# A change to a kernel

A Trainium2 kernel in Tile for eight cores. Each change is traced through the code before it is run; then its result is given, and at the end why.

## The inputs

From the reference program:

~~~python
kernel_name = 'mk_seq_preln_d1_jaxref_r8_9670b2'
~~~

The reference program's inputs, by name, type and shape, before any split over the cores:

~~~text
L0_attn_x: bfloat16 [16, 256, 128]
L0_attn_Wq: bfloat16 [128, 128]
L0_attn_Wk: bfloat16 [128, 128]
L0_attn_Wv: bfloat16 [128, 128]
L0_attn_Wo: bfloat16 [128, 128]
L0_ffn_Wqkv: bfloat16 [6, 128, 3072]
L0_ffn_q_scale: bfloat16 [6, 64]
L0_ffn_k_scale: bfloat16 [6, 64]
L0_ffn_Wo: bfloat16 [6, 1024, 128]
L0_ffn_ln_g: bfloat16 [6, 128]
L0_ffn_ln_b: bfloat16 [6, 128]
L0_ffn_W1: bfloat16 [6, 128, 682]
L0_ffn_b1: bfloat16 [6, 682]
L0_ffn_W2: bfloat16 [6, 341, 128]
L0_ffn_b2: bfloat16 [6, 128]
~~~

## The kernel

This version passes the check below.

~~~python
import contextlib
import math
import ml_dtypes
import numpy as np
from concourse import bass, mybir
from concourse.alu_op_type import AluOpType as Alu
F32 = mybir.dt.float32
BF = mybir.dt.bfloat16
Act = mybir.ActivationFunctionType
AX = mybir.AxisListType
DEPTH = 6
NEG = -1.0e30
def input_shard_spec():
    return {"L0_attn_x": (("core_a", "core_b", "hbm"), None, None)}
def _consts():
    cols = {}
    parts = []
    def add(name, arr):
        a = np.zeros((128, arr.shape[1]), np.float32)
        a[: arr.shape[0]] = arr
        o = sum(p.shape[1] for p in parts)
        cols[name] = (o, arr.shape[1])
        parts.append(a)
    add("ident", np.eye(128))
    add("ones", np.full((128, 128), 1.0 / 128))
    add("center", np.eye(128) - 1.0 / 128)
    p = np.arange(128)
    add("tri", np.where(p[None, :] > p[:, None], NEG, 0))
    E = np.zeros((128, 8, 128))
    for c in range(8):
        for half in range(2):
            E[half * 64:(half + 1) * 64, c, 2 * c + half] = 1
    add("E", E.reshape(128, 1024))
    pm = np.zeros((128, 128))
    pm[p, p ^ 32] = 1
    add("perm", pm)
    m = np.zeros((128, 2, 4, 2, 32), np.float32)
    a = p % 32
    b = np.arange(32)
    m[:, :, :, 0, :] = np.where(b[None, :] < a[:, None], NEG, 0)[:, None, None]
    m[:, :, :, 1, :] = np.where(b[None, :] > a[:, None], NEG, 0)[:, None, None]
    m[:32, 0, :, 0, :] = NEG
    add("lmask", m.reshape(128, 512))
    return np.concatenate(parts, 1).astype(ml_dtypes.bfloat16), cols
def _rope():
    half = np.arange(0, 64, 2, dtype=np.float64)
    inv = 1.0 / 10000.0 ** (half / 64)
    t = np.arange(256, dtype=np.float64)
    fr = t[:, None] * inv[None, :]
    base = (half + 0.4 * 64) / (1.4 * 64)
    power = (t - 128) / 16
    sc = base[None, :] ** power[:, None]
    cos, sin = np.cos(fr), np.sin(fr)
    out = np.zeros((128, 4, 256), np.float32)
    for which in range(2):
        s = sc if which == 0 else 1.0 / sc
        C = np.concatenate([cos * s, cos * s], 1).T
        S = np.concatenate([sin * s, -sin * s], 1).T
        out[:64, 2 * which] = C
        out[64:, 2 * which] = C
        out[:64, 2 * which + 1] = S
        out[64:, 2 * which + 1] = S
    return out.reshape(128, 1024)
def kernel(tc, ins, outs):
    with contextlib.ExitStack() as es:
        _Kernel(tc, ins, outs, es).run()
CH = [(0, 128), (128, 256), (341, 469), (469, 597), (256, 341), (597, 682)]
LNS = 65536.0
class _Kernel:
    def __init__(self, tc, ins, outs, es):
        self.tc, self.nc, self.ins, self.out = tc, tc.nc, ins, outs[0]
        self.cst = es.enter_context(tc.sbuf_pool(name="cst", bufs=1))
        self.wp = es.enter_context(tc.sbuf_pool(name="wp", bufs=2))
        self.dr = es.enter_context(tc.tile_pool(name="dr", bufs=2, space=bass.MemoryType.DRAM))
        self.ps = es.enter_context(tc.psum_pool(name="ps", bufs=3))
        self.wks = contextlib.ExitStack()
        self.wk = self.wks.enter_context(tc.sbuf_pool(name="wk", bufs=2))
        self.W = {}
        self.cur = 0
        self.last_tab = None
        self.tail = [False, False]
    def bank(self, tag, name, dt=F32):
        bufs = {"u": 3, "s": 3, "o": 2}[tag]
        return self.ps.tile([128, 512 if dt == F32 else 1024], dt, name="%s_%d" % (name, self.cur), tag="ps_" + tag, bufs=bufs)
    def tab_op(self, ins):
        if self.last_tab is not None:
            self.tc.add_manual_dep(ins.ins, self.last_tab.ins.name, mybir.DependencyInfo(
                mybir.DependencyClass.NoSync, mybir.DependencyReason.DATA), reason="table order")
        self.last_tab = ins
        return ins
    def act(self, *a, **k):
        return self.tab_op(self.nc.scalar.activation(*a, **k))
    def C(self, name, rows=128):
        o, n = self.cc[name]
        return self.cb[:rows, o:o + n]
    def pc(self, i, l):
        return self.pcol[:, i, l:l + 1]
    def setup(self):
        nc, ins, cst = self.nc, self.ins, self.cst
        cb_np, self.cc = _consts()
        cdram = nc.inline_tensor(cb_np, name="cbf")
        rdram = nc.inline_tensor(_rope(), name="rope")
        self.tab_op(nc.scalar.preload_act_table_set("natural_log_exp_and_others"))
        self.xrow = cst.tile([128, 2, 2, 128], BF, name="xrow")
        self.cb = cst.tile([128, cb_np.shape[1]], BF, name="cb")
        self.w0 = cst.tile([128, 4, 128], BF, name="w0")
        nc.sync.dma_start(self.xrow[:, 0], ins["L0_attn_x"][0, :, :].rearrange("(p i) d -> p i d", i=2))
        nc.scalar.dma_start(self.cb[:, 0:512], cdram[:, 0:512])
        for i, n in enumerate(["Wq", "Wk", "Wv", "Wo"]):
            (nc.sync if i % 2 else nc.scalar).dma_start(self.w0[:, i, :], ins["L0_attn_" + n][:, :])
        nc.sync.dma_start(self.xrow[:, 1], ins["L0_attn_x"][1, :, :].rearrange("(p i) d -> p i d", i=2))
        nc.sync.dma_start(self.cb[:, 512:], cdram[:, 512:])
        prow = cst.tile([6, 64 + 64 + 128 + 128 + 682 + 128], BF, name="prow")
        off = 0
        poff = {}
        for key, src, n in (("qs", "L0_ffn_q_scale", 64), ("ks", "L0_ffn_k_scale", 64), ("g", "L0_ffn_ln_g", 128),
                            ("b", "L0_ffn_ln_b", 128), ("b1", "L0_ffn_b1", 682), ("b2", "L0_ffn_b2", 128)):
            poff[key] = off
            nc.gpsimd.dma_start(prow[:, off:off + n], ins[src][:, :])
            off += n
        self.prow, self.poff = prow, poff
        self.rope = cst.tile([128, 2, 2, 256], F32, name="rope")
        self.load_layer(0)
        nc.sync.dma_start(self.rope[:], rdram[:, :].rearrange("p (a b c) -> p a b c", a=2, b=2))
        self.load_layer(1)
        self.epsb = cst.tile([128, 1], F32, name="epsb")
        nc.vector.memset(self.epsb[:], 1e-5)
        self.kb = cst.tile([16, 1], F32, name="kb")
        nc.vector.memset(self.kb[:], 0.5 * math.log(LNS))
        nc.vector.memset(self.kb[0:8, :], 0.5 * math.log(LNS) + math.log(8.0))
        self.xs = {}
        for b in range(2):
            for k in range(2):
                t = cst.tile([128, 256], BF, name="xs%d%d" % (b, k))
                nc.vector.memset(t[64:128, 0:1], 0.0)
                self.xs[b, k] = t
        self.x1 = [cst.tile([128, 256], F32, name="x1_%d" % b) for b in range(2)]
        self.sres = [cst.tile([128, 256], F32, name="sres%d" % b) for b in range(2)]
        self.mine = cst.tile([128, 2, 256], BF, name="mine")
        self.w0T = cst.tile([128, 4, 128], BF, name="w0T")
        self.w0p = cst.tile([128, 2, 16, 32], BF, name="w0p")
        nc.vector.memset(self.w0p[:], 0.0)
    def params(self):
        nc = self.nc
        pst = self.bank("s", "pst")
        self.pcol = self.cst.tile([128, 11, 6], F32, name="pcol")
        self.lnb = self.cst.tile([128, 6], BF, name="lnb")
        specs = [(i, h, k, 0, 64) for i, k in enumerate(("qs", "ks")) for h in (0, 64)]
        specs += [(2, 0, "g", 0, 128), (3, 0, "b", 0, 128), (4, 0, "b2", 0, 128)]
        specs += [(5 + i, 0, "b1", a, b) for i, (a, b) in enumerate(CH)]
        for i, o, k, a, b in specs:
            nc.tensor.matmul(pst[o:o + b - a, i * 6:i * 6 + 6], self.prow[:, self.poff[k] + a:self.poff[k] + b],
                             self.ident[:6, :6], start=True, stop=True)
        nc.vector.tensor_copy(self.pcol[:, 0:9, :], pst[:, 0:54].rearrange("p (a b) -> p a b", b=6))
        nc.vector.tensor_copy(self.pcol[:85, 9:11, :], pst[:85, 54:66].rearrange("p (a b) -> p a b", b=6))
        nc.vector.tensor_copy(self.lnb[:], self.pcol[:, 3, :])
    def load_layer(self, l):
        if l >= DEPTH:
            return
        nc, wp, ins = self.nc, self.wp, self.ins
        w = {}
        w["qkv"] = wp.tile([128, 3072], BF, name="qkv")
        nc.sync.dma_start(w["qkv"][:], ins["L0_ffn_Wqkv"][l, :, :])
        w["o"] = wp.tile([128, 8, 128], BF, name="wo")
        src = ins["L0_ffn_Wo"][l, :, :].rearrange("(g j d) n -> j d g n", g=4, j=4)
        for j in range(4):
            half, k = j // 2, j % 2
            nc.sync.dma_start(w["o"][half * 64:half * 64 + 64, k * 4:k * 4 + 4, :], src[j])
        w["1"] = wp.tile([128, 682], BF, name="w1")
        nc.sync.dma_start(w["1"][:], ins["L0_ffn_W1"][l, :, :])
        w["2"] = wp.tile([128, 3, 128], BF, name="w2")
        nc.sync.dma_start(w["2"][:, 0:2, :], ins["L0_ffn_W2"][l, 0:256, :].rearrange("(c p) n -> p c n", p=128))
        nc.sync.dma_start(w["2"][:85, 2, :], ins["L0_ffn_W2"][l, 256:341, :])
        self.W[l] = w
    def prep_layer(self, l, eng):
        if l >= DEPTH:
            return
        nc, wp, w = self.nc, self.wp, self.W[l]
        w["tab"] = wp.tile([128, 2, 2, 256], BF, name="tab", bufs=2)
        for i in (1, 0):
            eng.tensor_scalar(w["tab"][:, i], self.rope[:, i], self.pc(i, l), None, Alu.mult)
        w["1g"] = wp.tile([128, 682], BF, name="w1g", bufs=2)
        eng.tensor_scalar(w["1g"][:], w["1"][:], self.pc(2, l), None, Alu.mult)
        pb = self.bank("s", "pb")
        for i, (a, b) in enumerate(CH):
            nc.tensor.matmul(pb[:b - a, i:i + 1], w["1"][:, a:b], self.lnb[:, l:l + 1], start=True, stop=True)
        w["bias"] = wp.tile([128, 6], F32, name="bias")
        nc.vector.tensor_tensor(w["bias"][:, 0:4], pb[:, 0:4], self.pcol[:, 5:9, l], Alu.add)
        nc.vector.tensor_tensor(w["bias"][:85, 4:6], pb[:85, 4:6], self.pcol[:85, 9:11, l], Alu.add)
    def layernorm(self, b, src_b, src_sub, out_dt):
        nc, wk = self.nc, self.wk
        pm = self.bank("s", "pm")
        if out_dt == BF:
            nc.tensor.matmul(pm[:, 0:256], self.center, src_b, start=True, stop=True)
            xc = pm[:, 0:256]
        else:
            nc.tensor.matmul(pm[:, 0:256], self.ones, src_b, start=True, stop=True)
            xc = wk.tile([128, 256], out_dt, name="xc%d" % b)
            nc.vector.tensor_tensor(xc[:], src_sub, pm[:, 0:256], Alu.subtract)
        sq = wk.tile([128, 256], BF, name="lnsq%d" % b)
        nc.scalar.activation(sq[:], xc[:], Act.Square)
        pv = self.bank("s", "pvar")
        nc.tensor.matmul(pv[:, 0:256], self.ones, sq[:], start=True, stop=True)
        ve = wk.tile([128, 256], F32, name="ve%d" % b)
        self.act(ve[:], pv[:, 0:256], Act.Ln, bias=self.epsb[:])
        rs = wk.tile([128, 256], out_dt, name="rs%s%d" % ("f" if out_dt == F32 else "b", b))
        self.act(rs[:], ve[:], Act.Exp, scale=-0.5)
        return xc, rs
    def shift(self, b, k):
        nc, xs, s = self.nc, self.xs[b, k], self.sres[b]
        nc.vector.tensor_copy(xs[0:64, :], s[0:64, :])
        nc.vector.tensor_copy(xs[64:128, 1:256], s[64:128, 0:255])
        return xs
    def w0_prep(self):
        nc = self.nc
        pw = self.bank("s", "pw", BF)
        for i in range(4):
            nc.tensor.transpose(pw[:, i * 128:(i + 1) * 128], self.w0[:, i, :], self.ident)
        nc.vector.tensor_copy(self.w0T[:], pw[:, 0:512].rearrange("p (a b) -> p a b", a=4))
        nc.vector.tensor_copy(self.w0p[:, :, :, 0:8], self.w0T[:, 0:2, :].rearrange("p a (h d) -> p a h d", d=8))
    def first(self, b):
        nc, wk, ident = self.nc, self.wk, self.ident
        pxt = self.bank("s", "pxt", BF)
        for i in range(2):
            nc.tensor.transpose(pxt[:, i * 128:(i + 1) * 128], self.xrow[:, b, i, :], ident)
        x0 = wk.tile([128, 256], F32, name="x0_%d" % b, bufs=1)
        xb0 = wk.tile([128, 256], BF, name="xb0_%d" % b, bufs=1)
        pv_ = pxt[:, 0:256].rearrange("p (i q) -> p q i", i=2)
        nc.vector.tensor_copy(xb0[:].rearrange("p (q i) -> p q i", i=2), pv_)
        nc.scalar.copy(x0[:].rearrange("p (q i) -> p q i", i=2), pv_)
        yield 1.0
        xc, rs = self.layernorm(b, xb0[:], x0[:], BF)
        xn = wk.tile([128, 256], BF, name="xn0_%d" % b, bufs=1)
        nc.vector.tensor_tensor(xn[:], xc[:], rs[:], Alu.mult)
        yield 1.5
        if b == 0:
            self.w0_prep()
        qkT = wk.tile([128, 2, 4, 256], BF, name="qkT%d" % b, bufs=1, tag="kt%d" % b)
        for g2 in range(2):
            for which in range(2):
                pq = self.bank("u", "pq")
                for k in range(2):
                    g = g2 * 2 + k
                    nc.tensor.matmul(pq[:, k * 256:(k + 1) * 256],
                                     self.w0p[:, which, 4 * g:4 * g + 4, :].rearrange("p a b -> p (a b)"), xn[:],
                                     start=True, stop=True)
                dst = qkT[:, which, 2 * g2:2 * g2 + 2, :].rearrange("p a b -> p (a b)")
                if which == 0:
                    nc.scalar.activation(dst, pq[:], Act.Copy, scale=1.0 / math.sqrt(8.0))
                else:
                    nc.vector.tensor_copy(dst, pq[:])
            yield 1.0
        v9 = wk.tile([128, 2, 16, 9], BF, name="v9_%d" % b, bufs=1)
        nc.gpsimd.memset(v9[:], 1.0)
        pvv = self.bank("u", "pvv")
        for t in range(2):
            nc.tensor.matmul(pvv[:, t * 128:(t + 1) * 128], xn[:, t * 128:(t + 1) * 128], self.w0T[:, 2, :],
                             start=True, stop=True)
        nc.vector.tensor_copy(v9[:, :, :, 0:8], pvv[:, 0:256].rearrange("p (t h d) -> p t h d", t=2, d=8))
        yield 0.5
        po = self.bank("o", "po0")
        nmx = wk.tile([128, 16, 3], F32, name="nmx%d" % b, bufs=1)
        nm1 = wk.tile([128, 16], F32, name="nm1_%d" % b, bufs=1)
        S, P = {}, {}
        def scores(h):
            s = S[h] = self.bank("u", "s0")
            g, j = h // 4, h % 4
            r = slice(32 * j, 32 * j + 8)
            tri2 = self.C("tri").unsqueeze(1).to_broadcast([128, 2, 128])
            nc.tensor.matmul(s[:, 0:512].rearrange("p (a b) -> p a b", b=256)[:, :, 0:128], self.ident, tri2, start=True,
                             stop=False, skip_group_check=True)
            nc.tensor.matmul(s[:, 0:128], qkT[r, 0, g, 0:128], qkT[r, 1, g, 0:128], start=False, stop=False,
                             skip_group_check=True)
            nc.tensor.matmul(s[:, 128:384], qkT[r, 0, g, 128:256], qkT[r, 1, g, 0:256], start=False, stop=True,
                             skip_group_check=True)
            nc.vector.tensor_reduce(nmx[:, h, :], s[:, 0:384].rearrange("p (a b) -> p a b", a=3), AX.X, Alu.max,
                                    negate=True)
            nc.vector.tensor_tensor(nm1[:, h:h + 1], nmx[:, h, 1:2], nmx[:, h, 2:3], Alu.min)
        def soft(h):
            if h % 2 == 0:
                P[h // 2] = wk.tile([128, 1024], BF, name="P0_%d" % b, tag="P%d" % b)[:, 0:768].rearrange("p (a b) -> p a b", a=2)
            p = P[h // 2]
            s = S.pop(h)
            self.act(p[:, h % 2, 0:128], s[:, 0:128], Act.Exp, bias=nmx[:, h, 0:1])
            self.act(p[:, h % 2, 128:384], s[:, 128:384], Act.Exp, bias=nm1[:, h:h + 1])
        def pv(hp):
            p = P.pop(hp)
            ptp = self.bank("s", "ptp", BF)
            for i in range(6):
                nc.tensor.transpose(ptp[:, i * 128:(i + 1) * 128], p[:, i // 3, (i % 3) * 128:(i % 3 + 1) * 128],
                                    ident)
            pt = wk.tile([128, 1280], BF, name="pt0_%d" % b, tag="PT%d" % b)[:, 0:768].rearrange("p (a b) -> p a b", a=2)
            dst = pt.rearrange("p a b -> p (a b)")
            if hp % 3 == 2:
                nc.scalar.copy(dst, ptp[:, 0:768])
            else:
                nc.vector.tensor_copy(dst, ptp[:, 0:768])
            for k in range(2):
                h = 2 * hp + k
                o0 = po[:, h * 9:h * 9 + 9]
                o1 = po[:, 144 + h * 9:144 + h * 9 + 9]
                nc.tensor.matmul(o0, pt[:, k, 0:128], v9[:, 0, h, :], start=True, stop=True)
                nc.tensor.matmul(o1, pt[:, k, 128:256], v9[:, 0, h, :], start=True, stop=False)
                nc.tensor.matmul(o1, pt[:, k, 256:384], v9[:, 1, h, :], start=False, stop=True)
        for h in range(16 + 4):
            if h < 16:
                scores(h)
            if 2 <= h < 18:
                soft(h - 2)
            if h >= 4 and h % 2 == 0 and h - 4 < 16:
                pv((h - 4) // 2)
            yield 1.0
        aT = wk.tile([128, 256], BF, name="aT%d" % b, bufs=1)
        pat = self.bank("s", "pat", BF)
        rd = wk.tile([128, 2, 16], F32, name="rd0_%d" % b, bufs=1)
        pov = po[:, 0:288].rearrange("p (t h d) -> p t h d", t=2, d=9)
        nc.vector.reciprocal(rd[:], pov[:, :, :, 8])
        ar = wk.tile([128, 2, 16, 8], BF, name="ar0_%d" % b, bufs=1)
        for t in range(2):
            nc.vector.tensor_tensor(ar[:, t], pov[:, t, :, 0:8], rd[:, t].unsqueeze(2).to_broadcast([128, 16, 8]),
                                    Alu.mult)
            nc.tensor.transpose(pat[:, t * 128:(t + 1) * 128], ar[:, t].rearrange("p h d -> p (h d)"), ident)
        nc.vector.tensor_copy(aT[:], pat[:, 0:256])
        yield 1.0
        py0 = self.bank("s", "py0")
        nc.tensor.matmul(py0[:, 0:256], self.w0T[:, 3, :], aT[:], start=True, stop=True)
        x1 = self.x1[b]
        nc.vector.tensor_tensor(x1[:], x0[:], py0[:, 0:256], Alu.add)
        nc.vector.tensor_copy(xb0[:], x1[:])
        yield 1.0
        xc, rs = self.layernorm(b, xb0[:], x1[:], F32)
        nc.vector.tensor_tensor(self.sres[b][:], xc[:], rs[:], Alu.mult)
        yield 1.0
    def layer(self, b, l):
        nc, wk, ident, w = self.nc, self.wk, self.ident, self.W[l]
        qkv, tab = w["qkv"], w["tab"]
        xs = self.shift(b, 0)
        yield 0.5
        kt = wk.tile([128, 8, 256], BF, name="kt%d" % b, bufs=1, tag="kt%d" % b)
        qt = wk.tile([128, 8, 256], BF, name="qt%d" % b, bufs=1)
        raws, sqs, rbs = {}, {}, {}
        def raw(which, c2):
            gp = c2 // 2
            if gp not in sqs:
                sqs[gp] = wk.tile([128, 2, 4, 256], BF, name="sq%d" % b, bufs=1)
            p = self.bank("u", "pA")
            for k in range(2):
                base = 1024 * which + (2 * c2 + k) * 128
                nc.tensor.matmul(p[:, k * 256:(k + 1) * 256], qkv[:, base:base + 128], xs[:], start=True, stop=True)
            a = raws[which, c2] = wk.tile([128, 2, 256], BF, name="a%d" % b, bufs=8)
            nc.scalar.copy(a[:].rearrange("p a b -> p (a b)"), p[:])
            sq = sqs[gp][:, which, 2 * (c2 % 2):2 * (c2 % 2) + 2, :]
            nc.scalar.activation(sq.rearrange("p a b -> p (a b)"), p[:], Act.Square)
        def rr(gp):
            sq = sqs.pop(gp)
            pss = self.bank("s", "pss")
            for k in (4, 5, 6, 7, 0, 1, 2, 3):
                nc.tensor.matmul(pss[:, 0:256], self.C("E")[:, k * 128:(k + 1) * 128], sq[:, k // 4, k % 4, :],
                                 start=(k == 4), stop=(k == 3))
            ss = wk.tile([16, 256], F32, name="ss%d" % b)
            nc.vector.tensor_scalar(ss[:], pss[:16, 0:256], 1e-24, None, Alu.max)
            ln = wk.tile([16, 256], F32, name="lnss%d" % b)
            self.act(ln[:], ss[:], Act.Ln, scale=LNS)
            r = wk.tile([16, 256], BF, name="r%d" % b)
            self.act(r[:], ln[:], Act.Exp, scale=-0.5, bias=self.kb[:, 0:1])
            rd = self.dr.tile([16, 256], BF, name="rd%d" % b)
            nc.sync.dma_start(rd[:], r[:])
            rb = rbs[gp] = wk.tile([128, 8, 256], BF, name="rb%d" % b, bufs=2)
            for hh in range(2):
                src = rd[:].rearrange("(k h) t -> h k t", h=2)[hh]
                nc.sync.dma_start(rb[64 * hh:64 * hh + 64], src.unsqueeze(0).to_broadcast([64, 8, 256]))
        def rot(which, c2):
            a = raws.pop((which, c2))
            u = wk.tile([128, 2, 2, 256], BF, name="u%d" % b, bufs=3)
            nc.vector.tensor_tensor(u[:], a[:].unsqueeze(1).to_broadcast([128, 2, 2, 256]),
                                    tab[:, which].unsqueeze(2).to_broadcast([128, 2, 2, 256]), Alu.mult)
            p = self.bank("u", "pR")
            nc.tensor.matmul(p[:], ident, u[:, 0].rearrange("p a b -> p (a b)"), start=True, stop=False)
            nc.tensor.matmul(p[:], self.C("perm"), u[:, 1].rearrange("p a b -> p (a b)"), start=False, stop=True)
            dst = (qt if which == 0 else kt)[:, 2 * c2:2 * c2 + 2, :].rearrange("p a b -> p (a b)")
            o = which * 4 + 2 * (c2 % 2)
            nc.vector.tensor_tensor(dst, rbs[c2 // 2][:, o:o + 2, :].rearrange("p a b -> p (a b)"), p[:], Alu.mult)
        v4 = wk.tile([128, 8, 256], BF, name="v4_%d" % b, bufs=1)
        wv = qkv[:, 2048:3072].rearrange("p (g j d) -> p j g d", g=4, j=4)
        def values(w2):
            pv = self.bank("u", "pv4")
            for wi in range(2):
                for j in range(4):
                    wd = 2 * w2 + wi
                    nc.tensor.matmul(pv[32 * j:32 * j + 32, wi * 256:wi * 256 + 256],
                                     xs[:, 32 * wd:32 * wd + 32], wv[:, j], start=True, stop=True)
            nc.scalar.copy(v4[:, 2 * w2:2 * w2 + 2, :].rearrange("p a b -> p (a b)"), pv[:])
        Ps, Pns, PTs, Ss = {}, {}, {}, {}
        def s1(gp, half):
            pS = self.bank("s", "pS")
            nc.tensor.matmul(pS[:], ident, self.C("lmask"), start=True, stop=False, skip_group_check=True)
            hp = slice(64 * half, 64 * half + 64)
            for wd in range(8):
                t, gq = wd // 4, wd % 4
                for c4 in range(4):
                    c = 4 * gp + c4
                    col = (t * 4 + c4) * 64
                    o = slice(32 * gq, 32 * gq + 32)
                    lo = 32 if wd == 0 else 0
                    nc.tensor.matmul(pS[o, col + lo:col + 64], qt[hp, c, 32 * wd:32 * wd + 32],
                                     kt[hp, c, 32 * wd - 32 + lo:32 * wd + 32], start=False, stop=False,
                                     skip_group_check=True)
            nm = wk.tile([128, 8], BF, name="nm%d" % b)
            nc.vector.tensor_reduce(nm[:], pS[:].rearrange("p (a b) -> p a b", b=64), AX.X, Alu.max, negate=True)
            Ss[gp, half] = pS, nm
        def s2(gp, half):
            pS, nm = Ss.pop((gp, half))
            if half == 0:
                Ps[gp] = wk.tile([128, 1024], BF, name="P%d" % b, tag="P%d" % b)[:].rearrange("p (x a h b) -> p x a h b", x=2, a=8, h=2)
            P = Ps[gp]
            nc.tensor.matmul(pS[:], ident, nm[:].unsqueeze(2).to_broadcast([128, 8, 64]), start=False, stop=True,
                             skip_group_check=True)
            self.act(P[:, :, :, half, :].rearrange("p x a b -> p a x b"),
                     pS[:].rearrange("p (a x b) -> p a x b", a=8, x=2), Act.Exp)
        def norm(gp, half, eng):
            P = Ps[gp]
            if half == 0:
                Pns[gp] = wk.tile([128, 2, 8, 2, 32], BF, name="Pn%d" % b)
            den = wk.tile([128, 8], F32, name="den%d" % b)
            nc.vector.tensor_reduce(den[:], P[:, :, :, half, :].rearrange("p x a b -> p a x b"), AX.XY, Alu.add)
            rden = wk.tile([128, 8], F32, name="rden%d" % b)
            nc.vector.reciprocal(rden[:], den[:])
            eng.tensor_tensor(Pns[gp][:, :, :, half, :].rearrange("p x a b -> p a x b"),
                              P[:, :, :, half, :].rearrange("p x a b -> p a x b"),
                              rden[:].unsqueeze(2).unsqueeze(3).to_broadcast([128, 8, 2, 32]), Alu.mult)
        def trans(gp):
            Pn = Pns.pop(gp)
            pT = self.bank("s", "pT", BF)
            PT = wk.tile([128, 1280], BF, name="PT%d" % b, tag="PT%d" % b)
            for x_ in range(2):
                for t in range(2):
                    for gh in range(2):
                        a = (t * 2 + gh) * 2
                        o = gh * 512 + (1 - x_) * 256 + t * 128
                        nc.tensor.transpose(pT[:, o:o + 128], Pn[:, x_, a:a + 2, :, :].rearrange("p a h b -> p (a h b)"),
                                            ident)
            nc.vector.tensor_copy(PT[:, 0:1024], pT[:])
            PTs[gp] = PT
        OT = wk.tile([128, 2, 4, 256], BF, name="OT%d" % b, bufs=1)
        def pvs(gp):
            PT = PTs.pop(gp)
            pO = [self.bank("o", "pO%d" % k) for k in range(2)]
            for gh in range(2):
                g = 2 * gp + gh
                for wd in range(8):
                    for j in range(4):
                        r = slice(32 * j, 32 * j + 32)
                        st = v4[r, wd, g * 64:g * 64 + 64]
                        po = pO[j % 2][64 * (j // 2):64 * (j // 2) + 64, gh * 256:(gh + 1) * 256]
                        base = gh * 512 + 32 * wd
                        if wd == 7:
                            mv = PT[r, base:base + 32]
                            o_ = po[:, 32 * wd:32 * wd + 32]
                        else:
                            mv = PT[r, base:base + 576].rearrange("p (a k) -> p a k", k=288)[:, :, 0:32]
                            o_ = po[:, 32 * wd:32 * wd + 64].rearrange("p (a k) -> p a k", a=2)
                        nc.tensor.matmul(o_, st, mv, start=(wd == 0 and gh == 0), stop=(wd == 7),
                                         skip_group_check=True)
            for k in range(2):
                nc.scalar.copy(OT[:, k, 2 * gp:2 * gp + 2, :].rearrange("p a b -> p (a b)"), pO[k][:])
        for c2 in range(2):
            for which in (1, 0):
                raw(which, c2)
                yield 1.2
        rr(0)
        for c2 in range(2, 4):
            for which in (1, 0):
                raw(which, c2)
                yield 1.2
        rr(1)
        values(0)
        yield 0.8
        values(1)
        yield 0.8
        rot(1, 0)
        yield 1.2
        rot(0, 0)
        yield 1.2
        rot(1, 1)
        yield 1.2
        rot(0, 1)
        yield 1.2
        s1(0, 0)
        rot(1, 2)
        yield 1.2
        s1(0, 1)
        s2(0, 0)
        rot(0, 2)
        yield 1.2
        s2(0, 1)
        norm(0, 0, nc.gpsimd)
        rot(1, 3)
        yield 1.2
        norm(0, 1, nc.gpsimd)
        rot(0, 3)
        yield 1.2
        trans(0)
        yield 0.8
        s1(1, 0)
        s1(1, 1)
        values(2)
        yield 1.0
        s2(1, 0)
        values(3)
        yield 1.0
        s2(1, 1)
        norm(1, 0, nc.gpsimd)
        yield 1.0
        pvs(0)
        yield 1.0
        norm(1, 1, nc.vector)
        py = self.bank("s", "py")
        yield 1.0
        trans(1)
        for i in range(4):
            nc.tensor.matmul(py[:, 0:256], w["o"][:, (i // 2) * 4 + i % 2, :], OT[:, i // 2, i % 2, :], start=(i == 0), stop=False)
        yield 1.0
        pvs(1)
        yield 1.0
        for i in range(4):
            nc.tensor.matmul(py[:, 0:256], w["o"][:, (i // 2) * 4 + 2 + i % 2, :], OT[:, i // 2, 2 + i % 2, :], start=False, stop=(i == 3))
        sres = self.sres[b]
        nc.vector.tensor_tensor(sres[:], sres[:], py[:, 0:256], Alu.add)
        x2 = self.shift(b, 1)
        yield 1.0
        xc, rs = self.layernorm(b, x2[:], x2[:], BF)
        xn = wk.tile([128, 256], BF, name="xn%d" % b, bufs=1)
        nc.vector.tensor_tensor(xn[:], xc[:], rs[:], Alu.mult)
        yield 1.0
        hid = wk.tile([128, 3, 256], BF, name="hid%d" % b, bufs=1)
        pags, ges = [], []
        for i, (ia, ig) in enumerate(((0, 2), (1, 3), (4, 5))):
            (a0, a1), (g0, g1) = CH[ia], CH[ig]
            n = a1 - a0
            pag = self.bank("u", "pag")
            nc.tensor.matmul(pag[:n, 256:512], w["1g"][:, g0:g1], xn[:], start=True, stop=True)
            nc.tensor.matmul(pag[:n, 0:256], w["1g"][:, a0:a1], xn[:], start=True, stop=True)
            ge = wk.tile([128, 256], BF, name="ge%d" % b, bufs=3)
            self.act(ge[:n], pag[:n, 256:512], Act.Gelu, bias=w["bias"][:n, ig:ig + 1])
            nc.vector.scalar_tensor_tensor(hid[:n, i, :], pag[:n, 0:256], w["bias"][:n, ia:ia + 1], ge[:n], Alu.add,
                                           Alu.mult)
        self.tab_op(nc.scalar.preload_act_table_set("natural_log_exp_and_others"))
        yield 1.5
        pf = self.bank("s", "pf")
        for i, n in enumerate((128, 128, 85)):
            nc.tensor.matmul(pf[:, 0:256], w["2"][:n, i, :], hid[:n, i, :], start=(i == 0), stop=(i == 2))
        nc.vector.scalar_tensor_tensor(sres[:], pf[:, 0:256], self.pc(4, l), sres[:], Alu.add, Alu.add)
        if b == 1:
            self.load_layer(l + 2)
            self.prep_layer(l + 2, nc.gpsimd)
        yield 1.0
    def last(self, b):
        nc, wk = self.nc, self.wk
        fin = wk.tile([128, 2, 128], BF, name="fin%d" % b, bufs=1)
        tv = lambda t: t[:].rearrange("p (q i) -> p i q", i=2)
        nc.vector.tensor_tensor(fin[:], tv(self.x1[b]), tv(self.sres[b]), Alu.add)
        pfin = self.bank("s", "pfin", BF)
        for i in range(2):
            nc.tensor.transpose(pfin[:, i * 128:(i + 1) * 128], fin[:, i, :], self.ident)
        nc.vector.tensor_copy(self.mine[:, b, :], pfin[:, 0:256])
        yield 1.0
    def stream(self, b):
        yield from self.first(b)
        for l in range(DEPTH):
            yield from self.layer(b, l)
        yield from self.last(b)
    def run(self):
        nc, tc = self.nc, self.tc
        self.setup()
        self.ident, self.ones, self.center = self.C("ident"), self.C("ones"), self.C("center")
        def extra(g):
            first = True
            n = 0
            for c in g:
                yield c
                n += 1
                if n == 14:
                    self.params()
                    self.prep_layer(0, nc.vector)
                    self.prep_layer(1, nc.gpsimd)
        streams = [extra(self.stream(0)), self.stream(1)]
        t = [0.0, OFFSET]
        if True:
            while streams[0] is not None or streams[1] is not None:
                b = min((i for i in range(2) if streams[i] is not None), key=lambda i: t[i])
                try:
                    self.cur = b
                    if True:
                        t[b] += next(streams[b])
                except StopIteration:
                    streams[b] = None
        self.wks.close()
        with tc.sbuf_pool(name="fin", bufs=1) as pool:
            self.gather(pool)
    def gather(self, pool):
        nc, tc = self.nc, self.tc
        every = pool.tile([128, 8, 512], BF, name="every")
        with tc.collective(replica_groups=[list(range(8))], shared_outs=[every[:]], sems=1) as col:
            (recv,) = col.sems
            col.remote_dma_broadcast_einops(every[:], self.mine[:].rearrange("p a b -> p (a b)"), remote_sem=recv,
                                            repeat="R p f -> S p R f")
            col.wait_inc(recv, 16, acquire=[every[:]])
        for b in range(2):
            (nc.sync if b else nc.scalar).dma_start(
                self.out[:, :, :].rearrange("(r s) (p i) d -> s p r (i d)", s=2, i=2)[b],
                every[:, :, b * 256:(b + 1) * 256])
OFFSET = 22.0
PRIO = 300
~~~

## The check

Each version is built for the chip and then run in the instruction-level simulator with its race detector on. The run must end, and the outputs must be finite and agree with the reference within bounds. A version can fail by a data race, a semaphore race, a deadlock, NaN or inf, wrong values, a read of memory that it has not written, or a refusal by the build. The simulator fills memory that was never written with NaN and refuses most reads of bytes that still belong to an earlier tile. Tile gives a tile its slot at its first write; tiles of one tag take their slots in the order in which the code first writes them, while other ready work may be reordered; a deadlock over slots is found when the kernel is built.

## Change 1, to the kernel above

~~~diff
--- before.py
+++ after.py
@@ -80,7 +80,7 @@
         self.last_tab = None
         self.tail = [False, False]
     def bank(self, tag, name, dt=F32):
-        bufs = {"u": 3, "s": 3, "o": 2}[tag]
+        bufs = {"u": 3, "s": 2, "o": 2, "w": 1}[tag]
         return self.ps.tile([128, 512 if dt == F32 else 1024], dt, name="%s_%d" % (name, self.cur), tag="ps_" + tag, bufs=bufs)
     def tab_op(self, ins):
         if self.last_tab is not None:
@@ -90,6 +90,8 @@
         return ins
     def act(self, *a, **k):
         return self.tab_op(self.nc.scalar.activation(*a, **k))
+    def keep_warm(self):
+        self.nc.tensor.matmul(self.warm[:], self.ident, self.C("lmask"), start=True, stop=True, skip_group_check=True)
     def C(self, name, rows=128):
         o, n = self.cc[name]
         return self.cb[:rows, o:o + n]
@@ -583,6 +585,7 @@
                     self.params()
                     self.prep_layer(0, nc.vector)
                     self.prep_layer(1, nc.gpsimd)
+        self.warm = self.bank("w", "warm")
         streams = [extra(self.stream(0)), self.stream(1)]
         t = [0.0, OFFSET]
         if True:
@@ -590,6 +593,7 @@
                 b = min((i for i in range(2) if streams[i] is not None), key=lambda i: t[i])
                 try:
                     self.cur = b
+                    self.keep_warm()
                     if True:
                         t[b] += next(streams[b])
                 except StopIteration:
~~~

### Trace

1. The diff, hunk by hunk.
 - `bank`: tag "s" goes from 3 slots to 2; a new tag "w" gets 1 slot.
 - `keep_warm`: a matmul of `ident` by `lmask` into `self.warm`.
 - `run`: `self.warm = self.bank("w", "warm")` before the streams, and `self.keep_warm()` before every `next(streams[b])`.

2. Space: 3 u + 2 s + 2 o + 1 w is 8 banks of 2 KiB. The Trainium skill's PSUM page gives 8 banks per partition, so the pool fits exactly, as 3 + 3 + 2 did.

3. Is the new matmul legal? `self.ident` is set after `setup()` and before the first call. The offset of `lmask` is 128·4 + 1024 + 128 = 1664 and its width is 512, inside `cb[:, 512:]`, which `nc.sync.dma_start(self.cb[:, 512:], ...)` fills. The output is [128, 512] fp32, one bank, written by TensorE. The operands are bf16 in SBUF with K=128. Closed as legal.

4. Does the warm bank disturb an accumulation? `start=True` clears the bits of one 2 KiB bank only, and tag "w" has that bank to itself. Nothing reads it. Successive writes come from one engine, and matmuls finish in program order (the Trainium skill, TensorE page). Closed.

5. With two "s" slots, where are three such tiles alive? Within a layer, step starts measured from the layer's start are: shift 0; raws 0.5 to 8.9, with `rr(0)` at 5.3; `rr(1)` 10.1; rots 11.7 to 20.1; `s1(0, 0)` 16.5; `s1(0, 1)` and `s2(0, 0)` 17.7; `s2(0, 1)` 18.9; `trans(0)` 21.3; both `s1(1, ·)` 22.1; `s2(1, 0)` 23.1; `s2(1, 1)` 24.1; `trans(1)` and first py matmuls 27.1; last py matmuls and add 29.1; `layernorm` 30.1; FFN 31.1; pf 32.6; end 33.6.

6. `first` costs 1 + 1.5 + 2 + 0.5 + 20 + 3 = 28. Stream 0 enters layer l at 28 + 33.6·l; stream 1 at 50 + 33.6·l because `OFFSET = 22.0`. So stream 1 at phase p meets stream 0 at p + 22, or p − 11.6 in the next layer.

7. Both `s1(1, ·)` tiles are alive from 22.1 to 23.1. For stream 0 that is stream 1 phase 0.1 to 1.1: only `raw(1, 0)` at 0.5, tag "u". For stream 1 it is stream 0 phase 10.5 to 11.5: `values(1)`, tag "u". Closed.

8. py lives from 27.1 to 29.1. Stream 0's py meets stream 1's `rr(0)` at 5.3: py plus pss, two. Stream 1's py covers stream 0 phase 15.5 to 17.5: py plus pS(0,0), two; py's last reader is traced at 17.5, before `s1(0, 1)` at 17.7. Closed.

9. Stream 1's `layernorm` at 30.1 falls at stream 0 phase 18.5, between `s1(0, 1)` at 17.7 and `s2(0, 1)` at 18.9. In absolute numbers for stream 1 layer 0: stream 0 is in layer 1, which begins at 61.6, so its steps fall at 79.3 and 80.5; stream 1's layernorm is at 80.1. At that point pS(0,1) holds one slot.

10. That layernorm is called with BF, so `xc = pm[:, 0:256]` stays in PSUM. pm takes the second slot and is last read by `nc.vector.tensor_tensor(xn[:], xc[:], rs[:], Alu.mult)`. `pv = self.bank("s", "pvar")` needs a third slot.

11. Can either holder leave first? pm waits for xn, which waits for rs, then ve, then pvar. pS(0,1) leaves after the Exp in `s2(0, 1)`, issued through `self.act`. `tab_op` adds a dependency of each such instruction on `self.last_tab`; in traced order the layernorm's Ln and Exp come at 80.1 and that Exp at 80.5, so it cannot go until Ln has. Ln reads pvar. Could reordering free the slot? The table-order edge is explicit, so no other ready work breaks it. The cycle is: pvar needs a slot, the slot needs s2's Exp, that Exp needs the layernorm's Ln, that Ln needs pvar. With three slots pvar took the third.

12. Among the remaining places: the F32 layernorm copies xc to SBUF and frees pm; `params`, `prep_layer` and `ptp` tiles are freed in their own steps. Stream 0's layernorm at 30.1 meets stream 1 at 8.1, a raw only. No earlier fault appears.

13. Forecast: the warm matmul and the bank total are sound, but the reduced "s" ring makes a certain cycle at stream 1 layer 0 against stream 0 layer 1. It depends on slots and on fixed edges, so it should be found as a deadlock when the kernel is built.

Verdict before the run: it deadlocks (chance of passing: 4 in 100).

### Result

The version deadlocked.

~~~text
concourse.bass_interp.DeadlockException: Deadlock detected!
Tile w2_2419 (needed by I-2420, InstDMACopy from kernel.py::174) is waiting for a slot of tag 'w2' (without tag= or offset=, a tile's tag is its name) of pool 'wp' (bufs=2); all of that tag's slots are held by w2_137, w2_150.
Tile w1_4863 (needed by I-4864, InstDMACopy from kernel.py::172) is waiting for a slot of tag 'w1' (without tag= or offset=, a tile's tag is its name) of pool 'wp' (bufs=2); all of that tag's slots are held by w1_2417, w1_3640.
Tile w1g_2425 (needed by I-2426, InstTensorScalarPtr from kernel.py::185) is waiting for a slot of tag 'w1g' (without tag= or offset=, a tile's tag is its name) of pool 'wp' (bufs=2); all of that tag's slots are held by w1g_381, w1g_396.
Tile tab_3645 (needed by I-3646, InstTensorScalarPtr from kernel.py::183) is waiting for a slot of tag 'tab' (without tag= or offset=, a tile's tag is its name) of pool 'wp' (bufs=2); all of that tag's slots are held by tab_2422, tab_393.
Tile qkv_3633 (needed by I-3634, InstDMACopy from kernel.py::165) is waiting for a slot of tag 'qkv' (without tag= or offset=, a tile's tag is its name) of pool 'wp' (bufs=2); all of that tag's slots are held by qkv_141, qkv_2410.
Tile pvar_1_2348 (needed by I-2349, InstMatmult from kernel.py::205) is waiting for a slot of tag 'ps_s' of pool 'ps' (bufs=2); all of that tag's slots are held by pS_0_2298, pm_1_2344.
Tile wo_3635 (needed by I-3636, InstDMACopy from kernel.py::170) is waiting for a slot of tag 'wo' (without tag= or offset=, a tile's tag is its name) of pool 'wp' (bufs=2); all of that tag's slots are held by wo_143, wo_2412.
If the tiles on a line above must be live at the same time, raise bufs= for their tag or give some of them another tag.
Core 0, ins I-2351, InstActivation from kernel.py::92 deadlocked waiting for instruction I-2349, InstMatmult from kernel.py::205 to complete in instruction I-2351
[cut]
~~~

## Trying a fix

Steps 10 and 11 found it: pvar_1_2348 (I-2349) lacks a ps_s slot held by pS_0_2298 and pm_1_2344, and Ln I-2351 waits for I-2349. The repair must return the third "s" slot; only "u" spares one at every step boundary, for a short-lived warm tile.

~~~diff
--- before.py
+++ after.py
@@ -81,5 +81,5 @@
         self.tail = [False, False]
     def bank(self, tag, name, dt=F32):
-        bufs = {"u": 3, "s": 2, "o": 2, "w": 1}[tag]
+        bufs = {"u": 3, "s": 3, "o": 2}[tag]
         return self.ps.tile([128, 512 if dt == F32 else 1024], dt, name="%s_%d" % (name, self.cur), tag="ps_" + tag, bufs=bufs)
     def tab_op(self, ins):
@@ -92,5 +92,6 @@
         return self.tab_op(self.nc.scalar.activation(*a, **k))
     def keep_warm(self):
-        self.nc.tensor.matmul(self.warm[:], self.ident, self.C("lmask"), start=True, stop=True, skip_group_check=True)
+        warm = self.bank("u", "warm")
+        self.nc.tensor.matmul(warm[:], self.ident, self.C("lmask"), start=True, stop=True, skip_group_check=True)
     def C(self, name, rows=128):
         o, n = self.cc[name]
@@ -586,5 +587,4 @@
                     self.prep_layer(0, nc.vector)
                     self.prep_layer(1, nc.gpsimd)
-        self.warm = self.bank("w", "warm")
         streams = [extra(self.stream(0)), self.stream(1)]
         t = [0.0, OFFSET]
~~~

The "s" ring has three slots again and the banks total 3 + 3 + 2 = 8. The new risk is the "u" ring. At a step boundary only the score tiles of `first` stay alive there, two at most, and the two streams' score phases do not overlap. The warm tile takes the third slot and frees it after one matmul. An unread PSUM tile and shifted scheduling are small remaining risks. Chance of passing: 91 in 100.

The patched version passed the check.

The run confirms the restored "s" slot with a warm tile in "u", as one patch in simulation; it was not run on a chip. The patch cures the fault and gives up the dedicated warm bank: the matmul may now wait for a "u" slot. "only "u" spares one" is false: by traced order "s" holds at most two tiles and "o" one at any step boundary, so by that count either could take the warm tile. "The repair must return the third "s" slot" is too strong as well: copying `xc` to SBUF in the BF layernorm, as the F32 branch does, would free pm before pvar needs its slot and break this cycle. Neither alternative was run.

## Why change 1 failed

A slot comes free only after the last access to its tile, so a ring needs room for every tile whose release waits on a later tile of that ring, and for that later tile as well. Here two slots held pS and pm, and none was left for pvar, on which the release of both waited. The rule comes from Tile's slots and from the edges that `tab_op` adds. Before the change, `"s": 3` protected `pv = self.bank("s", "pvar")`: the variance tile took the third slot.

On a chip. The build stops while the instructions are being ordered, so no program exists and nothing reaches a chip.

The trace in hindsight. The forecast was right. Steps 9 to 11 decided it, and they hold. The build's refusal agrees with step 11's argument that reordering could not break the cycle. The patched version bears out the `keep_warm` operands; it does not test step 4's separate bank, since it has no tag "w" and totals 3 + 3 + 2.

To carry over. When a change takes a slot from a shared PSUM tag, merge the two streams' traced times and count tiles alive at once. Include a tile that stays in PSUM until a later tile's result returns, and the forced activation order that can keep the other stream's tile from being released.
